# A change to a kernel

A Trainium2 kernel in raw Bass. Each change is traced through the code before it is run; then its result is given, and at the end why.

## The inputs

From the reference program:

~~~python
kernel_name = 'mk_perceiver_d1_seqx_r2_a2e981'
~~~

The reference program's inputs, by name, type and shape:

~~~text
x: float32 [2, 128, 2048]
ctx_4096: float32 [2, 2048, 2048]
L0_xattn_x1_scale: float32 [1]
L0_xattn_x1_zp: float32 [1]
L0_xattn_x2_scale: float32 [1]
L0_xattn_x2_zp: float32 [1]
L0_attn_attn_qkvw: float32 [2048, 6144]
L0_attn_attn_qkvb: float32 [6144]
L0_attn_attn_ow: float32 [2048, 2048]
L0_attn_attn_ob: float32 [2048]
L0_ffn_W_base: float32 [2048, 2048]
L0_ffn_b_base: float32 [2048]
L0_ffn_W_router: float32 [8, 2048]
L0_ffn_A: float32 [8, 16, 2048]
L0_ffn_B: float32 [8, 2048, 16]
~~~

## The kernel

This version passes the check below. Parts that the changes do not touch are left out, as marked.

~~~python
import concourse.bass as bass
from concourse import mybir
from contextlib import ExitStack
B, T, D = 2, 128, 2048
P = 128
HEADS, HD = 32, 64
EXPERTS, RANK = 8, 16
LORA_SCALING = 32.0 / RANK
EPS = 1e-5
KT = D // P
COLS = 512
CH = D // COLS
PIECES = 4
KP = KT // PIECES
PIECE = KP * COLS
GROUPS = HEADS * HD // COLS
TILES = COLS // P
AW = EXPERTS * RANK + EXPERTS
SCALE = HD ** -0.5
ROUND = 1.5 * 2.0 ** 23
QMAX, QMID = 255.0, 128.0
CTX_PIECES = B * CH * PIECES
CTX_SLOTS = 2 * PIECES
OW0 = 3 * GROUPS
BASE0 = OW0 + CH
LORA = BASE0 + 1
def perceiver_layer(nc, x_in, ctx_pieces, quant_in, qkv_pieces, qk_bias_in, v_bias_in, ow_pieces, ob_in,
                    base_pieces, base_bias_in, aw_pieces, expert_b_in, out):
    fp32, f32r, bf16, u32 = mybir.dt.float32, mybir.dt.float32r, mybir.dt.bfloat16, mybir.dt.uint32
    ALU = mybir.AluOpType
    ACT = mybir.ActivationFunctionType
    AX = mybir.AxisListType
    ctx = ExitStack()
    with ctx:
        def sb(name, shape, dt=fp32):
            return ctx.enter_context(nc.sbuf_tensor(name, shape, dt))
        def sem(name):
            return ctx.enter_context(nc.semaphore(name))
        x = sb("x", [P, B, D])
        xT_hi = sb("xT_hi", [P, KT, B * T], f32r)
        xT_lo = sb("xT_lo", [P, KT, B * T], f32r)
        attT_hi = sb("attT_hi", [P, KT, B * T], f32r)
        attT_lo = sb("attT_lo", [P, KT, B * T], f32r)
        raw = sb("raw", [P, PIECES, PIECE])
        hwT_hi, hwT_lo = (attT_lo[:, i, :] for i in range(2))
        expert_b_hi, expert_b_lo = (attT_hi[:, i * KT // 2:(i + 1) * KT // 2, :].rearrange("p k t -> p (k t)")
                                    for i in range(2))
        with nc.sbuf_tensor("ctx_raw", [P, CTX_SLOTS, PIECE], fp32) as ctx_raw:
# ... lines 49 to 51 left out
        group = sb("group", [P, 3, 1024])
        qT = group[:, 0, :].rearrange("p (t n) -> p t n", t=TILES)
        kT = group[:, 1, :].rearrange("p (t n) -> p t n", t=TILES)
        v = group[:, 2, :].rearrange("p (b n) -> p b n", b=B)
        xn = group[:, 0:2, :].rearrange("p a n -> p (a n)")
# ... lines 57 to 60 left out
        xqT = soft[:, :, :].rearrange("p a n -> p (a n)").bitcast(bf16).rearrange(
            "p (b k t) -> p b k t", b=B, k=KT)
        h_part = soft[:, 0, :]
        h = soft[:, 1, :]
# ... lines 65 to 71 left out
        ones_bf = sb("ones_bf", [P, P], bf16)
        qk_bias = sb("qk_bias", [P, 2 * KT])
        quant = sb("quant", [P, 4])
        inv_s1, inv_s2, off1, off2, s12, col_scale, off12 = (sb(n, [P, 1]) for n in (
# ... lines 76 to 80 left out
        var_eps, root, inv_root, better, rstd, xq_scale, xq_bias = (sb(n, [P, B]) for n in (
            "var_eps", "root", "inv_root", "better", "rstd", "xq_scale", "xq_bias"))
        row_max, neg_max, exp_sum, inv_sum = (sb(n, [P, 4, TILES]) for n in (
            "row_max", "neg_max", "exp_sum", "inv_sum"))
        expert_ids = sb("expert_ids", [P, EXPERTS])
# ... lines 86 to 91 left out
        top2_weight = sb("top2_weight", [P, B, 2])
        ps = ctx.enter_context(nc.psum_tensor("ps", [P, 8, COLS], fp32))
        SET_A, SET_B = 0, 2
        SCORES, PROBST, ATT = 4, 6, 7
        x_in_done = [sem(f"x_in_done{b}") for b in range(B)]
        quant_in_done = sem("quant_in_done")
        qk_bias_done = sem("qk_bias_done")
        ctx_in = [sem(f"ctx_in{s}") for s in range(CTX_SLOTS)]
        weights_in = [sem(f"weights_in{j}") for j in range(PIECES)]
        row_in = [sem(f"row_in{i}") for i in range(2)]
        constants = sem("constants")
        ident_zero = sem("ident_zero")
        setup = sem("setup")
        quant_ready = sem("quant_ready")
        root_arg, root_done = sem("root_arg"), sem("root_done")
        xq_affine = sem("xq_affine")
        xq_scaled = sem("xq_scaled")
        xq_ready = sem("xq_ready")
        xq_summed = sem("xq_summed")
        xq_turned = sem("xq_turned")
        xqT_ready = sem("xqT_ready")
        ctx_scaled = sem("ctx_scaled")
        ctx_rounded = sem("ctx_rounded")
        ctx_quantised = sem("ctx_quantised")
        ctx_used = sem("ctx_used")
        col_ready = sem("col_ready")
        x0_stats = sem("x0_stats")
        col_added = sem("col_added")
        x1_ready = sem("x1_ready")
        x1_stats = sem("x1_stats")
        normalised = sem("normalised")
        xn_turned = sem("xn_turned")
        xT_hi_ready = sem("xT_hi_ready")
        xT_ready = sem("xT_ready")
        w_hi_ready = sem("w_hi_ready")
        w_ready = sem("w_ready")
        w_used = sem("w_used")
        m0_done = sem("m0_done")
        qk_stored = sem("qk_stored")
        k0_stored = sem("k0_stored")
        v_stored = sem("v_stored")
        scored = sem("scored")
        max_ready, neg_max_ready = sem("max_ready"), sem("neg_max_ready")
        exp_ready = sem("exp_ready")
        inv_sum_ready = sem("inv_sum_ready")
        probs_ready = sem("probs_ready")
        probs_turned = sem("probs_turned")
        probsT_ready = sem("probsT_ready")
        att_done = sem("att_done")
        att_hi_ready = sem("att_hi_ready")
        att_ready = sem("att_ready")
        bias_added = sem("bias_added")
        x2_ready = sem("x2_ready")
        x2_stats = sem("x2_stats")
        h_part_ready = sem("h_part_ready")
        h_ready = sem("h_ready")
        route_exps = sem("route_exps")
        route_arg = sem("route_arg")
        hw_ready = sem("hw_ready")
        hw_turned = sem("hw_turned")
        hwT_ready = sem("hwT_ready")
        expert_b_hi_ready = sem("expert_b_hi_ready")
        expert_b_ready = sem("expert_b_ready")
        out_summed = sem("out_summed")
        out_ready = sem("out_ready")
        stored = sem("stored")
        block = ctx.enter_context(nc.Block())
        def ctx_slot(c, j):
            return c % 2 * PIECES + j
        def ctx_bank(n):
            return SET_A if n % 2 else SET_B
        def columns(n):
            return bass.ds(n * COLS, COLS)
        @block.sync
        def _(sp):
            sp.dma_start(quant[:, :], quant_in.partition_broadcast(P)).then_inc(quant_in_done, 16)
            sp.dma_start(x[:, 0, :], x_in[0, :, :]).then_inc(x_in_done[0], 16)
            def ctx_piece(c, slot):
                sp.dma_start(ctx_raw[:, slot, :], ctx_pieces[c, slot % PIECES, :, :]).then_inc(ctx_in[slot], 16)
# ... lines 171 to 173 left out
            for slot in range(PIECES, CTX_SLOTS):
                ctx_piece(1, slot)
            sp.dma_start(qk_bias[:, :], qk_bias_in).then_inc(qk_bias_done, 16)
            with sp.Fori(1, B * CH // 2) as pair:
                for slot in range(CTX_SLOTS):
                    sp.wait_ge(ctx_rounded, (pair - 1) * CTX_SLOTS + slot + 1)
                    ctx_piece(2 * pair + slot // PIECES, slot)
            def weight_piece(source, c, w, j):
                sp.wait_ge(w_ready, (w - 1) * PIECES + j + 1)
                width = source.shape[-1]
                sp.dma_start(raw[:, j, 0:width], source[c, j, :, :]).then_inc(weights_in[j], 16)
# ... lines 185 to 206 left out
        def _(pool):
# ... lines 208 to 217 left out
            for b in range(B):
                for n in range(CH):
                    pool.wait_ge(col_ready, b * CH + n + 1)
                    pool.tensor_tensor(col_term[:, :], col_term[:, :], x[:, b, columns(n)], ALU.add)\
                        .then_inc(col_added, 1)
            pool.wait_ge(ctx_used, CTX_PIECES)
# ... lines 224 to 226 left out
            for b in range(B):
                pool.wait_ge(normalised, b + 1)
                pool.tensor_tensor(x[:, b, :], x[:, b, :], rows[:, 1, :], ALU.add).then_inc(bias_added, 1)
            pool.wait_ge(bias_added, B)
            pool.dma_start(expert_b, expert_b_in).then_inc(row_in[1], 16)
# ... lines 232 to 234 left out
            for b in range(B):
                pool.wait_ge(normalised, B + b + 1)
                pool.tensor_tensor(x[:, b, :], x[:, b, :], rows[:, 0, :], ALU.add).then_inc(bias_added, 1)
        @block.scalar
        def _(act):
            def ln_root(k, b):
                act.wait_ge(root_arg, k)
                act.activation(root[:, b:b + 1], var_eps[:, b:b + 1], ACT.Sqrt).then_inc(root_done, 1)
            def xq_scale_shift(b):
                act.wait_ge(xq_affine, b + 1)
                if b:
                    act.wait_ge(xq_summed, b)
                act.activation(xn, x[:, b, :], ACT.Identity, scale=xq_scale[:, b:b + 1],
                               bias=xq_bias[:, b:b + 1]).then_inc(xq_scaled, 1)
            def xq_sums(b):
                act.wait_ge(xq_ready, b + 1)
                act.activation(xn, xq, ACT.Copy, accum_out=row_sum[:, b:b + 1]).then_inc(xq_summed, 1)
            def xq_copies(b):
                for i in range(2):
                    act.wait_ge(xq_turned, 2 * b + i + 1)
                    act.activation(xqT[:, b, 8 * i:8 * i + 8, :].rearrange("p k t -> p (k t)"),
                                   ps[:, 4 + 2 * b + i, :].bitcast(bf16), ACT.Copy).then_inc(xqT_ready, 1)
            def ctx_scale(c, j):
                part = ctx_raw[:, ctx_slot(c, j), :]
                act.wait_ge(ctx_in[ctx_slot(c, j)], 16 * (c // 2 + 1))
                act.activation(part, part, ACT.Identity, scale=inv_s2[:, 0:1],
                               bias=quant[:, 3:4]).then_inc(ctx_scaled, 1)
            def ctx_columns(b, n):
                c = b * CH + n
                act.wait_ge(ctx_used, PIECES * (c + 1))
                if not (b == 0 and isinstance(n, int) and n == 0):
                    act.wait_ge(x1_ready, c)
                act.activation(col_term[:, :], ps[:, ctx_bank(n) + 1, :], ACT.Identity, scale=col_scale[:, 0:1],
                               bias=row_term[:, b:b + 1]).then_inc(col_ready, 1)
            def xT_round(k, b, tiles=range(4)):
                for i in tiles:
                    act.wait_ge(xn_turned, k + i + 1)
                    act.activation(xT_hi[:, 4 * i:4 * i + 4, b * T:(b + 1) * T],
                                   ps[:, 4 + i, :].rearrange("p (k t) -> p k t", k=4), ACT.Copy)\
                       .then_inc(xT_hi_ready, 1)
            def ctx_scales(first, last):
                for p in range(first, last + 1):
                    ctx_scale(p // PIECES, p % PIECES)
            act.wait_ge(quant_ready, 1)
# ... lines 279 to 285 left out
            ln_root(2, 1)
            act.wait_ge(quant_ready, 2)
            ctx_columns(0, 0)
            ctx_scales(8, 8)
            xq_scale_shift(1)
            ctx_scales(9, 11)
            ctx_columns(0, 1)
            xq_sums(1)
            ctx_scales(12, 15)
            ctx_columns(0, 2)
            ctx_scales(16, 17)
            xq_copies(1)
            ctx_scales(18, 19)
            ctx_columns(0, 3)
            ctx_scales(20, 22)
            ln_root(3, 0)
            act.wait_ge(quant_ready, 3)
            ctx_scales(23, 23)
            ctx_columns(1, 0)
            ctx_scales(24, 26)
            xT_round(0, 0, range(0, 2))
            ctx_scales(27, 27)
            xT_round(0, 0, range(2, 4))
            ctx_columns(1, 1)
            ctx_scales(28, 30)
            ctx_columns(1, 2)
            ctx_scales(31, 31)
            def split(w, j, used=None, width=PIECE):
                act.wait_ge(weights_in[j], 16 * (w + 1))
                if used is not None:
                    act.wait_ge(w_used, used)
                if width == PIECE:
                    dst, src = w_hi[:, j, :], raw[:, j, :]
                else:
                    dst = w_hi[:, j, 0:2 * width].rearrange("p (k c) -> p k c", k=KP)[:, :, 0:AW]
                    src = raw[:, j, 0:width].rearrange("p (k c) -> p k c", k=KP)
                act.activation(dst, src, ACT.Copy).then_inc(w_hi_ready, 1)
            def split_next(w, j):
                split(w + 1, j, PIECES * w + j + 1)
            def store_qk(which, g, w, guard=None, tiles=range(TILES)):
                act.wait_ge(w_used, PIECES * (w + 1))
                if guard is not None:
                    act.wait_ge(*guard)
                dst, first = (qT, SET_A) if which == 0 else (kT, SET_B)
                for t in tiles:
                    ins = act.activation(dst[:, t, :], ps[:, first + t // 2, 256 * (t % 2):256 * (t % 2) + 256],
                                         ACT.Identity, bias=qk_bias[:, bass.ds(which * KT + g * TILES + t, 1)])
                ins.then_inc(qk_stored, 1)
            def exps(g, q):
                act.wait_ge(neg_max_ready, 4 * g + q + 1)
                if q >= 2:
                    act.wait_ge(probs_turned, 4 * g + q - 1)
                for t in range(TILES):
                    ins = act.activation(probs[:, q % 2, t * T:(t + 1) * T],
                                         ps[:, SCORES + q % 2, t * T:(t + 1) * T], ACT.Exp, scale=SCALE,
                                         bias=neg_max[:, q, t:t + 1], accum_out=exp_sum[:, q, t:t + 1])
                ins.then_inc(exp_ready, 1)
            def copy_probsT(g, q):
                act.wait_ge(probs_turned, 4 * g + q + 1)
                if q >= 2:
                    act.wait_ge(att_done, 2 * g + 1)
                act.activation(probsT[:, q % 2, :], ps[:, PROBST, :], ACT.Copy).then_inc(probsT_ready, 1)
            def att_round(g, b):
                act.wait_ge(att_done, 2 * g + b + 1)
                act.activation(attT_hi[:, bass.ds(g * TILES, TILES), b * T:(b + 1) * T],
                               ps[:, ATT, :].rearrange("p (t n) -> p t n", t=TILES), ACT.Copy)\
                   .then_inc(att_hi_ready, 1)
            act.wait_ge(ctx_rounded, CTX_PIECES - PIECES)
            split(0, 0)
            split(0, 1)
            ctx_columns(1, CH - 1)
            split(0, 2)
            ln_root(4, 1)
            split(0, 3)
            xT_round(4, 1)
            act.wait_ge(qk_bias_done, 16)
            for j in range(PIECES):
                split_next(0, j)
            for j in range(PIECES - 1):
                split_next(1, j)
            store_qk(0, 0, 1, (xn_turned, 8))
            split_next(1, 3)
            for j in range(PIECES - 1):
                split_next(2, j)
            store_qk(1, 0, 2, tiles=range(0, 2))
            split_next(2, 3)
            def attention_1(g, w):
                exps(g, 0)
                exps(g, 1)
                split_next(w, 0)
                copy_probsT(g, 0)
                split_next(w, 1)
                copy_probsT(g, 1)
                exps(g, 2)
                exps(g, 3)
                split_next(w, 2)
                att_round(g, 0)
                copy_probsT(g, 2)
            with act.Fori(1, GROUPS) as g:
                wq = 3 * g
                attention_1(g - 1, wq)
                store_qk(0, g, wq, (scored, 4 * g))
                split_next(wq, 3)
                copy_probsT(g - 1, 3)
                split_next(wq + 1, 0)
                att_round(g - 1, 1)
                split_next(wq + 1, 1)
                split_next(wq + 1, 2)
                store_qk(1, g, wq + 1)
                split_next(wq + 1, 3)
                for j in range(PIECES):
                    split_next(wq + 2, j)
            attention_1(GROUPS - 1, OW0)
            copy_probsT(GROUPS - 1, 3)
            att_round(GROUPS - 1, 1)
            split(OW0 + 1, 3, PIECES * OW0 + 6)
            for w in (OW0 + 1, OW0 + 2):
                for j in range(PIECES):
                    split_next(w, j)
            ln_root(5, 0)
            split_next(OW0 + 3, 0)
            split_next(OW0 + 3, 1)
            xT_round(8, 0)
            split_next(OW0 + 3, 2)
# ... lines 410 to 414 left out
            for j in range(PIECES):
                split(LORA, j, PIECES * BASE0 + j + 1, width=KP * AW)
            for j in range(PIECES):
                split_next(LORA, j)
            act.wait_ge(w_used, PIECES * (LORA + 1))
            for b in range(B):
                act.activation(h_part[:, b * AW:(b + 1) * AW], ps[:, 4 + b, AW:2 * AW], ACT.Copy)\
                   .then_inc(h_part_ready, 1)
            for b in range(B):
                act.wait_ge(route_arg, b + 1)
                act.activation(route_exp[:, b, :], h[:, b * AW + P:(b + 1) * AW], ACT.Exp,
                               bias=route_max[:, b:b + 1], accum_out=route_sum[:, b:b + 1])\
                   .then_inc(route_exps, 1)
            for w in (LORA + 1, LORA + 2):
# ... lines 429 to 431 left out
        def _(dve):
            steps = [0]
            def step(ins):
                steps[0] += 1
                ins.then_inc(setup, 1)
                dve.wait_ge(setup, steps[0])
            def ln_start(k, b):
                step(dve.bn_aggr(mean_var[:, b, :], stats[:, b, :, :].rearrange("p c s -> p (c s)")))
                dve.tensor_scalar(var_eps[:, b:b + 1], mean_var[:, b, 1:2], EPS, None, ALU.add)\
                   .then_inc(root_arg, 1)
            def ln_finish(k, b):
                dve.wait_ge(root_done, k)
                s = slice(b, b + 1)
                step(dve.reciprocal(inv_root[:, s], root[:, s]))
                step(dve.tensor_scalar(better[:, s], var_eps[:, s], inv_root[:, s], root[:, s], ALU.mult, ALU.add))
                step(dve.tensor_scalar(better[:, s], better[:, s], 0.5, None, ALU.mult))
                step(dve.reciprocal(rstd[:, s], better[:, s]))
            def normalise(b):
                dve.tensor_scalar(xn, x[:, b, :], mean_var[:, b, 0:1], rstd[:, b:b + 1], ALU.subtract, ALU.mult)\
                   .then_inc(normalised, 1)
            def quant_terms():
                dve.wait_ge(quant_in_done, 16)
                dve.reciprocal(inv_s1[:, :], quant[:, 0:1])
                dve.tensor_scalar(off1[:, :], quant[:, 1:2], -1.0, QMID, ALU.mult, ALU.add)
                dve.tensor_scalar(off2[:, :], quant[:, 3:4], -1.0, QMID, ALU.mult, ALU.add)
                step(dve.tensor_tensor(s12[:, :], quant[:, 0:1], quant[:, 2:3], ALU.mult))
                step(dve.tensor_tensor(off12[:, :], s12[:, :], off2[:, :], ALU.mult))
                dve.tensor_tensor(col_scale[:, :], s12[:, :], off1[:, :], ALU.mult)
                dve.reciprocal(inv_s2[:, :], quant[:, 2:3]).then_inc(quant_ready, 1)
            def to_integers(dst, a):
                return dve.tensor_scalar(dst, a, ROUND, ROUND + QMID, ALU.add, ALU.subtract)
            def cut(a):
                return dve.tensor_scalar(a, a, -QMID, QMAX - QMID, ALU.max, ALU.min)
            def ln1_stats(b, n):
                dve.bn_stats(stats[:, b, n, :], x[:, b, n * COLS:(n + 1) * COLS]).then_inc(x0_stats, 1)
            def ln1_start(b):
                dve.wait_ge(x0_stats, CH * (b + 1))
                ln_start(b + 1, b)
            def ln1_affine(b):
                ln_finish(b + 1, b)
                s = slice(b, b + 1)
                step(dve.tensor_scalar(xq_scale[:, s], rstd[:, s], inv_s1[:, 0:1], None, ALU.mult))
                step(dve.tensor_scalar(xq_bias[:, s], xq_scale[:, s], mean_var[:, b, 0:1], -1.0, ALU.mult, ALU.mult))
                dve.tensor_scalar(xq_bias[:, s], xq_bias[:, s], quant[:, 1:2], None, ALU.add).then_inc(xq_affine, 1)
            def ln1_quantise(b):
                dve.wait_ge(xq_scaled, b + 1)
                if b:
                    dve.wait_ge(xq_turned, 2)
                step(to_integers(xq, xn))
                cut(xq).then_inc(xq_ready, 1)
# ... lines 482 to 488 left out
            def ctx_cut(p):
                dve.wait_ge(ctx_rounded, p + 1)
                cut(ctx_q[:, p % PIECES, :]).then_inc(ctx_quantised, 1)
            def ctx_round(p):
                dve.wait_ge(ctx_scaled, p + 1)
                if p >= PIECES:
                    dve.wait_ge(ctx_used, p - PIECES + 1)
                to_integers(ctx_q[:, p % PIECES, :], ctx_raw[:, p % CTX_SLOTS, :]).then_inc(ctx_rounded, 1)
            def ctx_quantise(first, last):
                for p in range(first, last + 1):
                    ctx_round(p)
                    if p:
                        ctx_cut(p - 1)
            def x1_update(b, n):
                c = b * CH + n
                dve.wait_ge(col_added, c + 1)
                dve.scalar_tensor_tensor(out=x[:, b, columns(n)], in0=ps[:, ctx_bank(n), :], scalar=s12[:, 0:1],
                                         in1=col_term[:, :], op0=ALU.mult, op1=ALU.add).then_inc(x1_ready, 1)
                dve.wait_ge(x1_ready, c + 1)
                dve.bn_stats(stats[:, b, bass.ds(n, 1), :].rearrange("p a s -> p (a s)"), x[:, b, columns(n)])\
                   .then_inc(x1_stats, 1)
            def row_terms(b):
                dve.wait_ge(xq_summed, b + 1)
                step(dve.tensor_scalar(row_term[:, b:b + 1], off1[:, :], float(D), row_sum[:, b:b + 1],
                                       ALU.mult, ALU.add))
                dve.tensor_scalar(row_term[:, b:b + 1], row_term[:, b:b + 1], off12[:, 0:1], None,
                                  ALU.mult).then_inc(quant_ready, 1)
            def xT_rest(k, b, tiles=range(4)):
                for i in tiles:
                    dve.wait_ge(xT_hi_ready, k + i + 1)
                    part = xT_hi[:, 4 * i:4 * i + 4, b * T:(b + 1) * T].bitcast(fp32)
                    dve.tensor_tensor(xT_lo[:, 4 * i:4 * i + 4, b * T:(b + 1) * T],
                                      ps[:, 4 + i, :].rearrange("p (k t) -> p k t", k=4), part,
                                      ALU.subtract).then_inc(xT_ready, 1)
# ... lines 523 to 562 left out
            x1_update(1, 2)
            ctx_round(CTX_PIECES - 1)
            ctx_cut(CTX_PIECES - 1)
            def split(w, j, width=PIECE):
                dve.wait_ge(w_hi_ready, PIECES * w + j + 1)
                if width == PIECE:
                    dst, src, hi = w_lo[:, j, :], raw[:, j, :], w_hi[:, j, :].bitcast(fp32)
                else:
                    both = w_hi[:, j, 0:2 * width].rearrange("p (k c) -> p k c", k=KP)
                    dst, hi = both[:, :, AW:2 * AW], both[:, :, 0:AW].bitcast(fp32)
                    src = raw[:, j, 0:width].rearrange("p (k c) -> p k c", k=KP)
                dve.tensor_tensor(dst, src, hi, ALU.subtract).then_inc(w_ready, 1)
            split(0, 0)
            split(0, 1)
            x1_update(1, CH - 1)
            dve.wait_ge(x1_stats, 2 * CH)
            ln_start(4, 1)
            split(0, 2)
            ln_finish(4, 1)
            dve.wait_ge(xn_turned, 4)
            normalise(1)
            split(0, 3)
            xT_rest(4, 1)
            def store_v(g, w, bank):
                dve.wait_ge(w_used, PIECES * (w + 1))
                for b in range(B):
                    dve.tensor_tensor(v[:, b, :], ps[:, bank + b, :], rows[:, 0, columns(g)], ALU.add)\
                       .then_inc(v_stored, 1)
            dve.wait_ge(row_in[0], 16)
            for j in range(PIECES - 1):
                split(1, j)
            store_v(0, 0, SET_B)
            split(1, 3)
            for j in range(PIECES):
                split(2, j)
            for j in range(PIECES - 1):
                split(3, j)
            dve.wait_ge(qk_bias_done, 16)
            dve.wait_ge(w_used, PIECES * 3)
            for t in range(2, TILES):
                ins = dve.tensor_scalar(kT[:, t, :], ps[:, SET_B + t // 2, 256 * (t % 2):256 * (t % 2) + 256],
                                        qk_bias[:, KT + t:KT + t + 1], None, ALU.add)
            ins.then_inc(k0_stored, 1)
            def maxima(g, q):
                dve.wait_ge(scored, 4 * g + q + 1)
                dve.tensor_reduce(row_max[:, q, :], ps[:, SCORES + q % 2, :].rearrange("p (t n) -> p t n", t=TILES),
                                  AX.X, ALU.max).then_inc(max_ready, 1)
                dve.wait_ge(max_ready, 4 * g + q + 1)
                dve.tensor_scalar(neg_max[:, q, :], row_max[:, q, :], -SCALE, None, ALU.mult)\
                   .then_inc(neg_max_ready, 1)
            def divide_by_sums(g, q):
                dve.wait_ge(exp_ready, 4 * g + q + 1)
                dve.reciprocal(inv_sum[:, q, :], exp_sum[:, q, :]).then_inc(inv_sum_ready, 1)
                dve.wait_ge(inv_sum_ready, 4 * g + q + 1)
                for t in range(TILES):
                    part = probs[:, q % 2, t * T:(t + 1) * T]
                    ins = dve.tensor_scalar(part, part, inv_sum[:, q, t:t + 1], None, ALU.mult)
                ins.then_inc(probs_ready, 1)
            def att_rest(g, b):
                dve.wait_ge(att_hi_ready, 2 * g + b + 1)
                dve.tensor_tensor(attT_lo[:, bass.ds(g * TILES, TILES), b * T:(b + 1) * T],
                                  ps[:, ATT, :].rearrange("p (t n) -> p t n", t=TILES),
                                  attT_hi[:, bass.ds(g * TILES, TILES), b * T:(b + 1) * T].bitcast(fp32),
                                  ALU.subtract).then_inc(att_ready, 1)
            def attention_1(g, w):
                maxima(g, 0)
                maxima(g, 1)
                split(w, 3)
                divide_by_sums(g, 0)
                split(w + 1, 0)
                divide_by_sums(g, 1)
                split(w + 1, 1)
                maxima(g, 2)
                maxima(g, 3)
                divide_by_sums(g, 2)
                divide_by_sums(g, 3)
                split(w + 1, 2)
                att_rest(g, 0)
            with dve.Fori(1, GROUPS) as g:
                wq = 3 * g
                attention_1(g - 1, wq)
                split(wq + 1, 3)
# ... lines 645 to 648 left out
                for j in range(PIECES - 1):
                    split(wq + 3, j)
                store_v(g, wq + 2, SET_A)
            updates = [0]
            def x2_update(w, c, b, bank, used=None):
                dve.wait_ge(w_used, PIECES * (w + 1) if used is None else used)
                xc = x[:, b, c * COLS:(c + 1) * COLS]
                dve.tensor_tensor(xc, xc, ps[:, bank, :], ALU.add).then_inc(x2_ready, 1)
                updates[0] += 1
                dve.wait_ge(x2_ready, updates[0])
                dve.bn_stats(stats[:, b, c, :], xc).then_inc(x2_stats, 1)
# ... lines 660 to 663 left out
            for b in range(B):
                x2_update(OW0, 0, b, SET_B + b, used=PIECES * OW0 + 6)
            for j in range(PIECES - 1):
                split(OW0 + 2, j)
            for b in range(B):
                x2_update(OW0 + 1, 1, b, SET_A + b)
            split(OW0 + 2, 3)
            for j in range(PIECES - 1):
                split(OW0 + 3, j)
            for b in range(B):
                x2_update(OW0 + 2, 2, b, SET_B + b)
            split(OW0 + 3, 3)
            dve.wait_ge(m0_done, 1)
            x2_update(OW0 + 3, 3, 0, SET_A, used=PIECES * (OW0 + 3))
            dve.wait_ge(x2_stats, 2 * CH - 1)
            ln_start(5, 0)
# ... lines 680 to 683 left out
            xT_rest(8, 0)
            x2_update(OW0 + 3, 3, 1, SET_A + 1)
            dve.wait_ge(x2_stats, 2 * CH)
            ln_start(6, 1)
# ... lines 688 to 696 left out
            for j in range(PIECES):
                split(LORA, j, width=KP * AW)
            for j in range(PIECES):
                split(LORA + 1, j)
            for b in range(B):
                dve.wait_ge(h_part_ready, b + 1)
                dve.tensor_tensor(h[:, b * AW:(b + 1) * AW], ps[:, 4 + b, 0:AW], h_part[:, b * AW:(b + 1) * AW],
                                  ALU.add).then_inc(h_ready, 1)
            dve.wait_ge(h_ready, B)
            for b in range(B):
# ... lines 707 to 710 left out
            for b in range(B):
# ... lines 712 to 727 left out
                for e in range(EXPERTS):
                    part = h[:, b * AW + e * RANK:b * AW + (e + 1) * RANK]
                    ins = dve.tensor_scalar(part, part, combine[:, b, e:e + 1], None, ALU.mult)
                ins.then_inc(hw_ready, 1)
            split(LORA + 2, 0)
# ... lines 733 to 737 left out
            split(LORA + 2, 2)
            def out_update(c, bank):
                for b in range(B):
                    dve.wait_ge(out_summed, B * c + b + 1)
                    xc = x[:, b, c * COLS:(c + 1) * COLS]
                    dve.tensor_tensor(xc, xc, ps[:, bank + b, :], ALU.add).then_inc(out_ready, 1)
            dve.wait_ge(bias_added, 2 * B)
            out_update(0, SET_B)
            split(LORA + 2, 3)
            out_update(1, SET_A)
            for j in range(PIECES):
                split(LORA + 3, j)
            out_update(2, SET_B)
            out_update(3, SET_A)
        @block.tensor
        def _(pe):
            def ctx_chunk(b, n, bank0):
                c = b * CH + n
                for j in range(PIECES):
                    pe.wait_ge(ctx_quantised, PIECES * c + j + 1)
                    for k in range(KP):
                        kt = j * KP + k
                        moving = ctx_q[:, j, k * COLS:(k + 1) * COLS]
                        for lhsT, bank in ((xqT[:, b, kt, :], bank0), (ones_bf[:, :], bank0 + 1)):
                            ins = pe.matmul(ps[:, bass.ds(bank, 1), :].rearrange("p a n -> p (a n)"), lhsT, moving,
                                            start=kt == 0, stop=kt == KT - 1)
                    ins.then_inc(ctx_used, 1)
            def turn_xn(k, b):
                pe.wait_ge(normalised, k // 4 + 1)
                for i in range(4):
                    if k:
                        pe.wait_ge(xT_ready, k - 4 + i + 1)
                    for t in range(4):
                        kt = 4 * i + t
                        ins = pe.transpose(ps[:, 4 + i, t * P:(t + 1) * P], xn[:, kt * P:(kt + 1) * P], ident[:, :])
                    ins.then_inc(xn_turned, 1)
            def turn_xq(b):
                pe.wait_ge(xq_ready, b + 1)
                for i in range(2):
                    for t in range(8):
                        kt = 8 * i + t
                        ins = pe.transpose(ps[:, 4 + 2 * b + i, :].bitcast(bf16)[:, t * P:(t + 1) * P],
                                           xq[:, kt * P:(kt + 1) * P], ident_bf[:, :])
                    ins.then_inc(xq_turned, 1)
# ... lines 782 to 790 left out
            pe.wait_ge(xqT_ready, 4)
            with pe.Fori(0, 2) as n:
                pe.wait_ge(x1_ready, n + CH - 1)
                ctx_chunk(1, n, 2 - 2 * n)
            turn_xn(0, 0)
            with pe.Fori(2, CH) as n:
                pe.wait_ge(x1_ready, n + CH - 1)
                ctx_chunk(1, n, 6 - 2 * n)
            def tokens_piece(lhs_hi, lhs_lo, j, first_bank, batches, closes=True):
                for b in batches:
                    tok = slice(b * T, (b + 1) * T)
                    for k in range(KP):
                        kt = j * KP + k
                        cols = slice(k * COLS, (k + 1) * COLS)
                        for n, (a, w) in enumerate(((lhs_hi, w_hi), (lhs_hi, w_lo), (lhs_lo, w_hi))):
                            ins = pe.matmul(ps[:, first_bank + b, :], a[:, kt, tok], w[:, j, cols],
                                            start=kt == 0 and n == 0,
                                            stop=closes and kt == KT - 1 and n == 2)
                return ins
            def piece_ready(w, j):
                pe.wait_ge(w_ready, PIECES * w + j + 1)
            def tokens_chunk(lhs_hi, lhs_lo, w, bank):
                for j in range(PIECES):
                    piece_ready(w, j)
                    tokens_piece(lhs_hi, lhs_lo, j, bank, range(B)).then_inc(w_used, 1)
            def features_product(j, k, t, bank):
                kt = j * KP + k
                cols = slice(k * COLS + t * P, k * COLS + (t + 1) * P)
                for n, (wp, a) in enumerate(((w_hi, xT_hi), (w_hi, xT_lo), (w_lo, xT_hi))):
                    ins = pe.matmul(ps[:, bank + t // 2, 256 * (t % 2):256 * (t % 2) + 256],
                                    wp[:, j, cols], a[:, kt, :], start=kt == 0 and n == 0 and t % 2 == 0,
                                    stop=kt == KT - 1 and n == 2, skip_group_check=True)
                return ins
            def features_piece(w, j, bank):
                piece_ready(w, j)
                for k in range(KP):
                    for t in range(TILES):
                        ins = features_product(j, k, t, bank)
                ins.then_inc(w_used, 1)
            def features_first(w, bank, g):
                piece_ready(w, 0)
                for pair in range(B):
                    pe.wait_ge(v_stored, B * (g - 1) + pair + 1)
                    for k in range(KP):
                        for t in (2 * pair, 2 * pair + 1):
                            ins = features_product(0, k, t, bank)
                ins.then_inc(w_used, 1)
            pe.wait_ge(x1_ready, 2 * CH - 1)
            pe.wait_ge(xT_ready, 4)
            for j in range(PIECES):
                piece_ready(0, j)
                tokens_piece(xT_hi, xT_lo, j, SET_B, (0,))
                if j == 2:
                    turn_xn(4, 1)
            pe.wait_ge(xT_ready, 8)
            for j in range(PIECES):
                tokens_piece(xT_hi, xT_lo, j, SET_B, (1,)).then_inc(w_used, 1)
            pe.wait_ge(x1_ready, 2 * CH)
            for j in range(PIECES):
                features_piece(1, j, SET_A)
            pe.wait_ge(v_stored, B)
            for j in range(PIECES):
                features_piece(2, j, SET_B)
            def scores(g, b):
                if b:
                    pe.wait_ge(exp_ready, 4 * g + 2)
                tok = slice(b * T, (b + 1) * T)
                for t in range(TILES):
                    for odd in range(2):
                        r = slice(HD * odd, HD * (odd + 1))
                        ins = pe.matmul(ps[:, SCORES + odd, t * T:(t + 1) * T], qT[r, t, tok], kT[r, t, tok],
                                        start=True, stop=True)
                ins.then_inc(scored, 2)
            def turn_probs(g, q):
                pe.wait_ge(probs_ready, 4 * g + q + 1)
                if q:
                    pe.wait_ge(probsT_ready, 4 * g + q)
                for t in range(TILES):
                    ins = pe.transpose(ps[:, PROBST, t * T:(t + 1) * T], probs[:, q % 2, t * T:(t + 1) * T],
                                       ident[:, :])
                ins.then_inc(probs_turned, 1)
            def attend(g, b):
                pe.wait_ge(probsT_ready, 4 * g + 2 * b + 2)
                pe.wait_ge(v_stored, B * (g + 1))
                if b:
                    pe.wait_ge(att_ready, 2 * g + b)
                for t in range(TILES):
                    for odd in range(2):
                        head = 2 * t + odd
                        ins = pe.matmul(ps[HD * odd:HD * (odd + 1), ATT, t * T:(t + 1) * T],
                                        v[:, b, head * HD:(head + 1) * HD], probsT[:, odd, t * T:(t + 1) * T],
                                        start=True, stop=True)
                ins.then_inc(att_done, 1)
            pe.wait_ge(k0_stored, 1)
            with pe.Fori(1, GROUPS) as g:
                wq = 3 * g
                last = g - 1
                pe.wait_ge(qk_stored, 2 * g)
                scores(last, 0)
                features_first(wq, SET_A, g)
                turn_probs(last, 0)
                features_piece(wq, 1, SET_A)
                turn_probs(last, 1)
                scores(last, 1)
                features_piece(wq, 2, SET_A)
                attend(last, 0)
                turn_probs(last, 2)
                features_piece(wq, 3, SET_A)
                turn_probs(last, 3)
                features_piece(wq + 1, 0, SET_B)
                attend(last, 1)
                for j in range(1, PIECES):
                    features_piece(wq + 1, j, SET_B)
                pe.wait_ge(qk_stored, 2 * g + 1)
                tokens_chunk(xT_hi, xT_lo, wq + 2, SET_A)
            def ow_piece(w, j, bank, batches=range(B)):
                piece_ready(w, j)
                return tokens_piece(attT_hi, attT_lo, j, bank, batches)
            last = GROUPS - 1
            pe.wait_ge(qk_stored, 2 * GROUPS)
            scores(last, 0)
            pe.wait_ge(att_ready, 2 * last)
            ow_piece(OW0, 0, SET_B).then_inc(w_used, 1)
            turn_probs(last, 0)
            ow_piece(OW0, 1, SET_B).then_inc(w_used, 1)
            turn_probs(last, 1)
            scores(last, 1)
            ow_piece(OW0, 2, SET_B).then_inc(w_used, 1)
            attend(last, 0)
            turn_probs(last, 2)
            ow_piece(OW0 + 1, 0, SET_A).then_inc(w_used, 1)
            turn_probs(last, 3)
            pe.wait_ge(att_ready, 2 * last + 1)
            ow_piece(OW0, 3, SET_B, (0,))
            attend(last, 1)
            ow_piece(OW0 + 1, 1, SET_A).then_inc(w_used, 1)
            pe.wait_ge(att_ready, 2 * last + 2)
            ow_piece(OW0, 3, SET_B, (1,)).then_inc(w_used, 1)
            ow_piece(OW0 + 1, 2, SET_A).then_inc(w_used, 1)
            ow_piece(OW0 + 1, 3, SET_A).then_inc(w_used, 1)
            pe.wait_ge(x2_ready, 2)
            tokens_chunk(attT_hi, attT_lo, OW0 + 2, SET_B)
            pe.wait_ge(x2_ready, 4)
            for j in range(PIECES):
                ins = ow_piece(OW0 + 3, j, SET_A, (0,))
            ins.then_inc(m0_done, 1)
            for j in range(PIECES):
                tokens_piece(attT_hi, attT_lo, j, SET_A, (1,)).then_inc(w_used, 1)
                if j == 2:
                    turn_xn(8, 0)
            pe.wait_ge(x2_ready, 6)
            pe.wait_ge(xT_ready, 12)
            for j in range(PIECES):
                piece_ready(BASE0, j)
                tokens_piece(xT_hi, xT_lo, j, SET_B, (0,), closes=False)
                if j == 2:
                    turn_xn(12, 1)
            pe.wait_ge(xT_ready, 16)
            for j in range(PIECES):
                tokens_piece(xT_hi, xT_lo, j, SET_B, (1,), closes=False).then_inc(w_used, 1)
            for j in range(PIECES):
                piece_ready(LORA, j)
                for b in range(B):
                    for k in range(KP):
                        kt = j * KP + k
                        for n, a in enumerate((xT_hi, xT_lo)):
                            ins = pe.matmul(ps[:, 4 + b, 0:2 * AW], a[:, kt, b * T:(b + 1) * T],
                                            w_hi[:, j, k * 2 * AW:(k + 1) * 2 * AW],
                                            start=kt == 0 and n == 0, stop=kt == KT - 1 and n == 1)
                ins.then_inc(w_used, 1)
            def base_chunk(c, bank, pieces=range(PIECES)):
                for j in pieces:
                    piece_ready(LORA + c, j)
                    tokens_piece(xT_hi, xT_lo, j, bank, range(B), closes=False).then_inc(w_used, 1)
            def add_lora(c, bank, batches=range(B)):
                for b in batches:
                    tok = slice(b * T, (b + 1) * T)
                    for n, (a, w) in enumerate(((hwT_hi, expert_b_hi), (hwT_hi, expert_b_lo), (hwT_lo, expert_b_hi))):
                        ins = pe.matmul(ps[:, bank + b, :], a[:, tok], w[:, c * COLS:(c + 1) * COLS],
                                        start=False, stop=n == 2)
                    ins.then_inc(out_summed, 1)
# ... lines 972 to 991 left out
def _in_pieces(w, chunks):
    n = w.shape[1] // chunks
    return w.reshape(PIECES, KP, P, chunks, n).transpose(3, 0, 2, 1, 4).reshape(chunks, PIECES, P, KP * n)
def kernel(x, ctx_4096, L0_xattn_x1_scale, L0_xattn_x1_zp, L0_xattn_x2_scale, L0_xattn_x2_zp, L0_attn_attn_qkvw,
# ... lines 996 to 1022 left out
    args = [nc.dram_tensor(n, t.shape, mybir.dt.from_np(t.dtype), kind="ExternalInput").ap()
            for n, t in arrays.items()]
    out = nc.dram_tensor("out", (B, T, D), mybir.dt.float32, kind="ExternalOutput").ap()
# ... lines 1026 to 1029 left out
~~~

## The check

Each version is built for the chip and then run in the instruction-level simulator with its race detector on. The run must end, and the outputs must be finite and agree with the reference within bounds. A version can fail by a data race, a semaphore race, a deadlock, NaN or inf, wrong values, a read of memory that it has not written, or a refusal by the build. The simulator fills memory that was never written with NaN and refuses most reads of bytes that still belong to an earlier tile.

## Change 1, to the kernel above

~~~diff
--- before.py
+++ after.py
@@ -128,6 +128,7 @@
         w_used = sem("w_used")
         m0_done = sem("m0_done")
         qk_stored = sem("qk_stored")
+        k0_pair = sem("k0_pair")
         k0_stored = sem("k0_stored")
         v_stored = sem("v_stored")
         scored = sem("scored")
@@ -322,14 +323,16 @@
                 act.activation(dst, src, ACT.Copy).then_inc(w_hi_ready, 1)
             def split_next(w, j):
                 split(w + 1, j, PIECES * w + j + 1)
-            def store_qk(which, g, w, guard=None, tiles=range(TILES)):
+            def store_tile(which, g, t):
+                dst, first = (qT, SET_A) if which == 0 else (kT, SET_B)
+                return act.activation(dst[:, t, :], ps[:, first + t // 2, 256 * (t % 2):256 * (t % 2) + 256],
+                                      ACT.Identity, bias=qk_bias[:, bass.ds(which * KT + g * TILES + t, 1)])
+            def store_qk(which, g, w, guard=None):
                 act.wait_ge(w_used, PIECES * (w + 1))
                 if guard is not None:
                     act.wait_ge(*guard)
-                dst, first = (qT, SET_A) if which == 0 else (kT, SET_B)
-                for t in tiles:
-                    ins = act.activation(dst[:, t, :], ps[:, first + t // 2, 256 * (t % 2):256 * (t % 2) + 256],
-                                         ACT.Identity, bias=qk_bias[:, bass.ds(which * KT + g * TILES + t, 1)])
+                for t in range(TILES):
+                    ins = store_tile(which, g, t)
                 ins.then_inc(qk_stored, 1)
             def exps(g, q):
                 act.wait_ge(neg_max_ready, 4 * g + q + 1)
@@ -367,7 +370,9 @@
             split_next(1, 3)
             for j in range(PIECES - 1):
                 split_next(2, j)
-            store_qk(1, 0, 2, tiles=range(0, 2))
+            act.wait_ge(k0_pair, 1)
+            store_tile(1, 0, 0)
+            store_tile(1, 0, 1).then_inc(qk_stored, 1)
             split_next(2, 3)
             def attention_1(g, w):
                 exps(g, 0)
@@ -599,8 +604,8 @@
                 split(3, j)
             dve.wait_ge(qk_bias_done, 16)
             dve.wait_ge(w_used, PIECES * 3)
-            for t in range(2, TILES):
-                ins = dve.tensor_scalar(kT[:, t, :], ps[:, SET_B + t // 2, 256 * (t % 2):256 * (t % 2) + 256],
+            for t in (2, 3):
+                ins = dve.tensor_scalar(kT[:, t, :], ps[:, SET_B + 1, 256 * (t - 2):256 * (t - 1)],
                                         qk_bias[:, KT + t:KT + t + 1], None, ALU.add)
             ins.then_inc(k0_stored, 1)
             def maxima(g, q):
@@ -827,13 +832,16 @@
                     for t in range(TILES):
                         ins = features_product(j, k, t, bank)
                 ins.then_inc(w_used, 1)
+            def features_pair(pair, j, bank):
+                for k in range(KP):
+                    for t in (2 * pair, 2 * pair + 1):
+                        ins = features_product(j, k, t, bank)
+                return ins
             def features_first(w, bank, g):
                 piece_ready(w, 0)
                 for pair in range(B):
                     pe.wait_ge(v_stored, B * (g - 1) + pair + 1)
-                    for k in range(KP):
-                        for t in (2 * pair, 2 * pair + 1):
-                            ins = features_product(0, k, t, bank)
+                    ins = features_pair(pair, 0, bank)
                 ins.then_inc(w_used, 1)
             pe.wait_ge(x1_ready, 2 * CH - 1)
             pe.wait_ge(xT_ready, 4)
@@ -849,8 +857,11 @@
             for j in range(PIECES):
                 features_piece(1, j, SET_A)
             pe.wait_ge(v_stored, B)
-            for j in range(PIECES):
+            for j in range(PIECES - 1):
                 features_piece(2, j, SET_B)
+            piece_ready(2, PIECES - 1)
+            features_pair(0, PIECES - 1, SET_B).then_inc(k0_pair, 1)
+            features_pair(1, PIECES - 1, SET_B).then_inc(w_used, 1)
             def scores(g, b):
                 if b:
                     pe.wait_ge(exp_ready, 4 * g + 2)
~~~

### Trace

1. The diff, hunk by hunk.
- Hunk 1: declares semaphore `k0_pair`.
- Hunk 2: splits `store_tile` out of `store_qk` and drops the `tiles` argument; touches `qT`, `kT`, banks 0 to 3, `qk_stored`.
- Hunk 3: ScalarE's store of `kT` tiles 0, 1 for group 0 waits `k0_pair >= 1` instead of `w_used >= 12`; reads bank 2, writes `kT[:, 0:2, :]`.
- Hunk 4: VectorE's store of `kT` tiles 2, 3 has its PSUM index rewritten; bank 3.
- Hunk 5: splits `features_pair` out of `features_first`.
- Hunk 6: the last piece of weight chunk 2 runs pair 0 (bank 2), incrementing `k0_pair`, then pair 1 (bank 3), incrementing `w_used`.

2. Rewritten indices. `SET_B = 2`. Old VectorE index for t = 2: bank 2 + 1 = 3, columns 0:256; t = 3: bank 3, columns 256:512. New: `256 * (t - 2):256 * (t - 1)` gives 0:256 and 256:512 in `SET_B + 1` = 3. Identical. `store_tile(1, 0, t)` reads bank 2 + t // 2 = 2, columns 0:256 and 256:512, bias columns 16 and 17, as the old call with `range(0, 2)` did. The other `store_qk` calls pass at most four arguments, so the dropped parameter breaks none of them. `features_first` emits the same matmuls in the same order, and `ins` is still the last matmul of pair 1.

3. Counts. `w_used`: chunk 0 gives 4, chunk 1 gives 8, chunk 2 pieces 0 to 2 give 9, 10, 11, and `features_pair(1, 3, SET_B)` gives 12, still on the final matmul of the chunk. `k0_pair` is incremented once, outside any `Fori`, and waited once at 1, so one increment alone can meet the wait. `qk_stored`: `store_qk(0, 0, 1, ...)` gives 1, `store_tile(1, 0, 1)` gives 2, which matches `pe.wait_ge(qk_stored, 2 * g)` at g = 1. `piece_ready(2, 3)` waits `w_ready >= 12`, as `features_piece(2, 3, ...)` did. Each new matmul carries one increment.

4. Accumulation flags. In piece j = 3, kt runs 12 to 15, so `start=kt == 0 and ...` is false throughout; no bit is cleared. Each tile t still sees k = 0..3 and n = 0..2 in order, so every sum has the same terms in the same order, and `stop` falls on kt = 15, n = 2 per tile. Values are unchanged.

5. Is bank 2 complete when `k0_pair` fires? The incrementing matmul is k = 3, t = 1, n = 2, the last of pair 0. The Trainium skill, "TensorE: Matmul & The Clock Gate", states that matmuls start and end in program order, so one increment on the last is sound. All writes to tiles 0 and 1 from pieces 0 to 3 precede it. The read-after-write is closed by `act.wait_ge(k0_pair, 1)`.

6. Does ScalarE's earlier read of bank 2 collide with another engine? The Trainium skill, "PSUM — Partial Sum Buffer", warns that any two engines on one bank and quadrant collide, reads included.
- TensorE pair 1: t = 2, 3 give bank 2 + 1 = 3, a different bank.
- TensorE's next write to bank 2 is `features_piece(wq + 1, 0, SET_B)` at g = 1, behind `pe.wait_ge(qk_stored, 2 * g)` = 2, raised by the second `store_tile`.
- VectorE's last read of bank 2 is `store_v(0, 0, SET_B)` for b = 0. TensorE passes `pe.wait_ge(v_stored, B)` before chunk 2, so `k0_pair` carries that completion to ScalarE.
- VectorE's `kT` stores read bank 3 only, after `w_used >= 12`.
No pair meets on bank 2.

7. The destination. `kT` is `group[:, 1, :]`, shape [128, 4, 256]; tiles 0, 1 are elements 0:512 of that row, which alias `xn[:, 1024:1536]`. The last readers of `xn` are the transposes of `turn_xn(4, 1)`. ScalarE already passed `(xn_turned, 8)` in `store_qk(0, 0, 1, ...)`, earlier in its stream. The writer `normalise(1)` precedes those transposes through `normalised >= 2`. VectorE's writes go to elements 512:1024, disjoint. The bias read stands behind `act.wait_ge(qk_bias_done, 16)`. The reader `scores(0, 0)` waits `qk_stored >= 2` and `k0_stored >= 1`.

8. The removed wait `w_used >= 12`: did a later ScalarE instruction lean on it? The next is `split_next(2, 3)` = `split(3, 3, 12)`, which writes `w_hi[:, 3, :]`, the buffer pair 1 reads as `wp[:, j, cols]` with j = 3. Inside `split`, `act.wait_ge(w_used, used)` has used = 4·2 + 3 + 1 = 12, so the overwrite waits for the last matmul of pair 1. From there on ScalarE holds the same knowledge as before. Only the two `store_tile` activations run on the weaker wait, and steps 5 to 7 list everything they touch. VectorE's overwrite of `w_lo[:, 3, :]`, `split(3, 3)` in `attention_1`, waits `w_hi_ready >= 16`, which follows that same ScalarE split.

9. Can the new wait close a cycle? `k0_pair` needs `w_ready >= 12` (VectorE `split(2, 3)`), which needs `w_hi_ready >= 12` (ScalarE `split_next(1, 3)`), issued before the wait. ScalarE's `split_next(2, 0..2)` need `w_used` 9, 10, 11, given by pieces 0 to 2 without further ScalarE work. The incrementing matmul lies before the one that gave `w_used = 12`, so the wait is met no later than the old one. Pair 1 has no wait of its own.

10. Neighbours on the same engine. The two activations write disjoint `kT` tiles and neither reads the other's output; the increment on the second follows the earlier form, and ScalarE's queue is in order. The instruction before them, `split_next(2, 2)`, writes `w_hi[:, 2, :]`, unrelated. Operands are unchanged: fp32 PSUM read, SBUF write, a [128, 1] bias.

11. Resources. One more semaphore: about 80 are declared (2 + 8 + 4 + 2 in lists, roughly 63 single), against the 256 on the core, of which some are reserved (the count is in the Trainium skill, "Trainium Kernel Development and Optimization"). No SBUF or PSUM growth. The declarations of `w_hi` and `w_lo` (lines 49 to 51 or nearby) are left out; the changed lines use them as before.

12. Weighing. No count, index or flag changes, and no cycle appears. The riskiest new access is ScalarE's read of bank 2 while TensorE is still writing bank 3 of the same PSUM tensor; it is closed by `features_pair(0, PIECES - 1, SET_B).then_inc(k0_pair, 1)` with `act.wait_ge(k0_pair, 1)`. Next is the overwrite of `w_hi[:, 3, :]`, closed by `w_used >= 12` in `split`. The version should pass; the residual risk is a reported data race.

Verdict before the run: it passes the check (chance of passing: 94 in 100).

### Result

The version passed the check.

## Why change 1 passed

A near version failed with a data race:

~~~text
PsumBankConflict: PSUM bank conflict (core 0): Activation READ(ps) and the earlier DVE READ(ps) both use PSUM bank 3, partitions 0-31, and nothing orders them: the earlier instruction is DVE instruction #161 and engine Activation is only synchronized with DVE instructions through #157.
[cut]
~~~

From that version to this one:

~~~diff
--- before.py
+++ after.py
@@ -373,7 +373,5 @@
             act.wait_ge(k0_pair, 1)
             store_tile(1, 0, 0)
-            store_tile(1, 0, 1)
-            act.wait_ge(w_used, PIECES * 3)
-            store_tile(1, 0, 2).then_inc(qk_stored, 1)
+            store_tile(1, 0, 1).then_inc(qk_stored, 1)
             split_next(2, 3)
             def attention_1(g, w):
@@ -607,6 +605,8 @@
             dve.wait_ge(qk_bias_done, 16)
             dve.wait_ge(w_used, PIECES * 3)
-            dve.tensor_scalar(kT[:, 3, :], ps[:, SET_B + 1, 256:512], qk_bias[:, KT + 3:KT + 4], None, ALU.add)\
-               .then_inc(k0_stored, 1)
+            for t in (2, 3):
+                ins = dve.tensor_scalar(kT[:, t, :], ps[:, SET_B + 1, 256 * (t - 2):256 * (t - 1)],
+                                        qk_bias[:, KT + t:KT + t + 1], None, ALU.add)
+            ins.then_inc(k0_stored, 1)
             def maxima(g, q):
                 dve.wait_ge(scored, 4 * g + q + 1)
~~~

It holds because each bank of the `kT` store has one reader. ScalarE's `store_tile(1, 0, 0)` and `store_tile(1, 0, 1)` read bank 2 only, behind `act.wait_ge(k0_pair, 1)`, raised by the last matmul of pair 0. VectorE's `for t in (2, 3)` takes both halves of `ps[:, SET_B + 1, ...]`, bank 3, behind `w_used >= 12`. The two engines wait on TensorE, not on each other, so the split by bank is what keeps them apart.

The near version split inside bank 3: ScalarE's `store_tile(1, 0, 2)` read columns 0:256 and VectorE read `ps[:, SET_B + 1, 256:512]`, both released by `wait_ge(w_used, PIECES * 3)`. The message reports an Activation read and DVE read #161 on bank 3 with nothing ordering them; these two lines are likely the pair.

The rule comes from the Trainium skill, "PSUM — Partial Sum Buffer": two engines on one bank and quadrant collide, read against read and at disjoint columns too, and readers get wrong data. The message agrees. The overwrite of `w_hi[:, 3, :]` stays behind `act.wait_ge(w_used, used)` with used = 12. On the chip: not run.

The trace in hindsight. Step 6 decided it: it applied the bank rule, reads included, and found ScalarE on bank 2 and VectorE's `kT` stores on bank 3. Steps 5 and 8 closed the weaker wait. Step 11 miscounts: "roughly 63 single" and "about 80" are 61 single with `k0_pair`, 16 in lists, 77 in all. Step 11 noted that the declarations of `w_hi` and `w_lo` are left out and took them as used before. Step 3's "Each new matmul carries one increment" is false as worded: only the last matmul of each pair carries one. Step 12 ranked ScalarE against TensorE as the riskiest pair, while the near version broke on ScalarE against VectorE. The pass settles the residual doubt of a reported data race, in the simulator only.

To carry over. When the evacuation of a PSUM result is shared between ScalarE and VectorE, or one of them is released earlier, list the bank each read touches: two engines released by the same TensorE count need different banks or quadrants, or a wait between them, even at disjoint columns.
